# A change to a kernel

A Trainium2 kernel in raw Bass. Each change is traced through the code before it is run; then its result is given, and at the end why.

## The inputs

From the reference program:

~~~python
kernel_name = 'mk_adj_resnorm_d4_adj_r2_0cf339'
~~~

The reference program's inputs, by name, type and shape:

~~~text
x: float32 [32, 256, 128]
adj: float32 [256, 256]
L0_gnn_W1: float32 [256, 128]
L0_gnn_b1: float32 [256]
L0_gnn_g1: float32 [256]
L0_gnn_be1: float32 [256]
L0_gnn_W2: float32 [128, 256]
L0_gnn_b2: float32 [128]
L0_gnn_g2: float32 [128]
L0_gnn_be2: float32 [128]
L1_gnn_W_lin: float32 [128, 128]
L1_gnn_W_val: float32 [128, 128]
L1_gnn_a: float32 [4, 32]
L1_gnn_W_out: float32 [128, 128]
L1_gnn_src: int32 [256]
L1_gnn_dst: int32 [256]
L2_gnn_W1: float32 [128, 256]
L2_gnn_W2: float32 [256, 512]
L2_gnn_W3: float32 [512, 128]
L3_gnn_W: float32 [128, 128]
L3_gnn_a: float32 [256, 1]
~~~

## The kernel

This version passes the check below. Parts that the changes do not touch are left out, as marked.

~~~python
from contextlib import ExitStack
import concourse.bass as bass
from concourse import mybir
F32 = mybir.dt.float32
F32R = mybir.dt.float32r
I32 = mybir.dt.int32
ALU = mybir.AluOpType
ACT = mybir.ActivationFunctionType
AX_X = mybir.AxisListType.X
P = 128
B, N, D = 32, 256, 128
T = N // P
E = 256
ET = E // P
# ... lines 15 to 18 left out
GA, GB = H2A // P, H2B // P
Q = B // 2
IT = Q // 2
W = 2 * N
# ... lines 23 to 27 left out
def build(nc, x, adj, adj_t, w1_t, w2_t, bn_cols, wv_t, wq_t, a_head, wo_t, src,
          dst, edge_cols, l2w1, l2w2, l2w3, l3w, l3a, l3w_t, out):
    ctx = ExitStack()
    with ctx:
        def sb(name, shape, dt=F32, scope=ctx):
            return scope.enter_context(nc.sbuf_tensor(name, shape, dt))
        def sem(name):
            return ctx.enter_context(nc.semaphore(name))
        def hilo(name, shape, scope=ctx):
            return sb(name + "_hi", shape, F32R, scope), sb(name + "_lo", shape, F32R, scope)
        psum = ctx.enter_context(nc.psum_tensor("psum", [P, 8, 512], F32))
        def bank(k, n=1):
# ... lines 40 to 45 stand in the diff
                scope = ctx if k == len(makers) - 1 else ExitStack()
                made.append(make(scope))
                if scope is not ctx:
                    scope.close()
            return made
        ident = sb("ident", [P, P])
        ones = sb("ones", [P, P])
        iota_row = sb("iota_row", [P, N])
        iota_col = sb("iota_col", [P, T])
        adjs, wv_lo = in_turn(lambda c: sb("adjs", [P, 2, T, N], scope=c), lambda c: sb("wv_lo", [P, 2, ET, 2, D], F32R, c))
        adj_sb, adjt_sb = adjs[:, 0], adjs[:, 1]
        a_hat, wv_hi = in_turn(lambda c: hilo("a_hat", [P, T, N], c), lambda c: sb("wv_hi", [P, 2, ET, 2, D], F32R, c))
        wgt = hilo("wgt", [P, T, N])
        mask = sb("mask", [P, T, N])
        w1_raw, attn_t = in_turn(lambda c: sb("w1_raw", [P, H0], scope=c), lambda c: sb("attn_t", [P, ET, P], scope=c))
        x3_hi, (w1t, w2t, wvq) = in_turn(
            lambda c: sb("x3_hi", [P, 2, T, 2, D], F32R, c),
            lambda c: (hilo("w1t", [P, H0], c), sb("w2t", [P, H0 // P, D], scope=c), sb("wvq", [P, 2, D], scope=c)))
        wot = sb("wot", [P, D])
        head_a = sb("head_a", [P, HEADS])
        l2w1_raw, esb = in_turn(lambda c: sb("l2w1_raw", [P, H2A], scope=c), lambda c: sb("esb", [P, 2, ET, P // 2], scope=c))
        l2w1_s = hilo("l2w1_s", [P, H2A])
        l2w2_raw = sb("l2w2_raw", [P, GA, H2B])
        l2w2_s = hilo("l2w2_s", [P, GA, H2B])
        l2w3_s = sb("l2w3_s", [P, GB, D])
        l3w_s = sb("l3w_s", [P, D])
        l3wt_s = sb("l3wt_s", [P, D])
# ... lines 73 to 75 left out
        ext_lo, (sel, reset, same) = in_turn(
            lambda c: sb("ext_lo", [P, 2, 2, 2, N], F32R, c),
            lambda c: (sb("sel", [P, T, 2, E], F32R, c),
                       sb("reset", [P, 2, E], scope=c), sb("same", [P, 2, E], scope=c)))
        sel_src_t = sb("sel_src_t", [P, ET, N], F32R)
        log_a = sb("log_a", [P, E])
        scope_x = ExitStack()
        x0 = hilo("x0", [P, 2, T, 2, D], scope_x)
        scope_x.close()
# ... lines 85 to 95 stand in the diff
        picked, a_edge_done, log_ready = sem("picked"), sem("a_edge_done"), sem("log_ready")
        weights_split, wgt_ready = sem("weights_split"), sem("wgt_ready")
        bst1 = sb("bst1", [P, H0 // P, Q, 6])
        bst2 = sb("bst2", [P, Q, 6])
        bagg = sb("bagg", [P, 3, 2])
        bco = sb("bco", [P, 4, 3])
        scope_o = ExitStack()
# ... lines 103 to 109 stand in the diff
        h_stat, bn1_ready = sem("h_stat"), sem("bn1_ready")
        relu_ready, o_done, o_out = sem("relu_ready"), sem("o_done"), sem("o_out")
        o_stat, bn2_ready = sem("o_stat"), sem("bn2_ready")
        bn_chain, bn_var, bn_root, bn_eps = sem("bn_chain"), sem("bn_var"), sem("bn_root"), sem("bn_eps")
        def wait_apart(eng, own, signal, value):
            if not isinstance(value, int):
# ... lines 116 to 121 left out
        class LayerNorm:
            def __init__(self, tag, late):
# ... lines 124 to 132 left out
                self.root = sem(f"ln{tag}_root")
                self.one_stats, self.one_mean, self.one_var, self.one_root, self.one_rstd = (
                    (sem(f"ln{tag}_one_{k}") for k in ("stats", "mean", "var", "root", "rstd")) if late else [None] * 5)
# ... lines 136 to 149 left out
        def ln_var_eps(dve, p, ln):
# ... lines 151 to 153 left out
            dve.tensor_scalar(ln.v[:].rearrange("p s k -> p (s k)"), ln.ag[:].rearrange("p s k c -> p (s k) c")[:, :, 1],
                              LN_EPS, None, ALU.add).then_inc(ln.var, 1)
        def ln_power(pool, p, ln):
            pool.wait_ge(ln.var, p + 1 - ln.late)
            pool.tensor_tensor(ln.r[:].rearrange("p s k -> p (s k)"), ln.v[:].rearrange("p s k -> p (s k)"), mhalf[:],
                               ALU.pow).then_inc(ln.root, 1)
            pool.wait_ge(ln.root, p + 1 - ln.late)
            pool.tensor_tensor(ln.b[:].rearrange("p s k -> p (s k)"), ln.m[:].rearrange("p s k -> p (s k)"),
                               ln.r[:].rearrange("p s k -> p (s k)"), ALU.mult).then_inc(ln.rstd, 1)
# ... lines 163 to 167 left out
        def first_moments(dve, q, ln, shared):
# ... lines 169 to 179 left out
            dve.tensor_scalar(ln.v[:, s], ln.ag[:, s, :, 1], LN_EPS, None, ALU.add).then_inc(ln.one_var, 1)
        def first_power(pool, q, ln, shared):
# ... lines 182 to 184 left out
            if shared:
                pool.wait_ge(ln.one_root, q + 1)
                pool.tensor_tensor(ln.b[:, s], ln.m[:, s], ln.r[:, s], ALU.mult).then_inc(ln.one_rstd, 1)
# ... lines 188 to 201 left out
        def ln_root(act, p, ln):
            act.wait_ge(ln.mean, p + 1)
            act.activation(ln.v[:].rearrange("p s k -> p (s k)"), ln.ag[:].rearrange("p s k c -> p (s k) c")[:, :, 1],
                           ACT.Sqrt, bias=eps[:]).then_inc(ln.var, 1)
# ... lines 206 to 208 left out
        def ln_apply(dve, y, dst_of, p, s, ln):
            dve.wait_ge(ln.rstd, p + 1 - ln.late)
            for k in range(4):
                i = dve.tensor_scalar(dst_of(k // 2, k % 2), y(s, k // 2, k % 2), ln.ag[:, s, k, 0:1],
                                      ln.r[:, s, k:k + 1], ALU.subtract, ALU.mult)
            i.then_inc(ln.done, 1)
        def ln_scale(act, y, p, s, ln):
            act.wait_ge(ln.rstd, p + 1 - ln.late)
            for k in range(4):
                i = act.activation(y(s, k // 2, k % 2), y(s, k // 2, k % 2), ACT.Identity, bias=ln.b[:, s, k:k + 1],
                                   scale=ln.r[:, s, k:k + 1])
            i.then_inc(ln.done, 1)
        def three(pe, o, lhs, rhs, start, stop):
            pe.matmul(o, lhs[0], rhs[0], start=start, stop=False)
            pe.matmul(o, lhs[0], rhs[1], start=False, stop=False)
            return pe.matmul(o, lhs[1], rhs[0], start=False, stop=stop)
        bnt_ready, t1_done = sem("bnt_ready"), sem("t1_done")
        x1_hi, x1_lo = sem("x1_hi"), sem("x1_lo")
        x1_half_hi, x1_half_lo = sem("x1_half_hi"), sem("x1_half_lo")
# ... lines 228 to 234 stand in the diff
        xs_hi, xs_lo = sem("xs_hi"), sem("xs_lo")
        pt_done, pt_hi, pt_lo = sem("pt_done"), sem("pt_hi"), sem("pt_lo")
        h1_done, h1_hi, h1_lo = sem("h1_done"), sem("h1_hi"), sem("h1_lo")
        qt_done, qt_hi, qt_lo = sem("qt_done"), sem("qt_hi"), sem("qt_lo")
# ... lines 239 to 249 left out
        def row(p):
            return lambda s, t, j: xn[:, 2 * p + s, t, j, :]
        def last_sum(s, t, j):
            return ob[:, s, t, j, :]
        x_nat = x.rearrange("b (t n) d -> n t b d", n=P)
        out_nat = out.rearrange("b (t n) d -> n t b d", n=P)
        aggt, pt, s3 = in_turn(lambda c: hilo("aggt", [P, 2, W], c),
                               lambda c: hilo("pt", [P, 2, W], c), lambda c: hilo("s3", [P, 2, T, 2, D], c))
        x3_lo, l1 = in_turn(lambda c: sb("x3_lo", [P, 2, T, 2, D], F32R, c), lambda c: sb("l1", [P, 2, W], scope=c))
        setup1 = ExitStack()
        edge_i = sb("edge_i", [P, 2, E], I32, scope=setup1)
        edge_f = sb("edge_f", [P, 2, E], scope=setup1)
        key_row = sb("key_row", [P, E], scope=setup1)
        less = sb("less", [P, ET, E], scope=setup1)
        ecol_bc = sb("ecol_bc", [P, 2, ET, P], scope=setup1)
# ... lines 265 to 270 stand in the diff
        ext_hi = sb("ext_hi", [P, 2, 2, 2, N], F32R, late1)
        axt = sb("axt", [P, 2, W], scope=late1)
        late1.close()
        bnt = sb("bnt", [P, 2, W])
# ... lines 275 to 277 left out
        perm = sb("perm", [P, ET, E], scope=setup2)
        sorted_bc = sb("sorted_bc", [P, 2, E], scope=setup2)
        ssrc = sb("ssrc", [P, T, E], scope=setup2)
        sdst = sb("sdst", [P, T, E], scope=setup2)
        prod = sb("prod", [P, T, E], scope=setup2)
        diff = sb("diff", [P, 2, E], scope=setup2)
        sq = sb("sq", [P, T, N], scope=setup2)
        adj_dst = sb("adj_dst", [P, T, E], scope=setup2)
# ... lines 286 to 289 left out
        ecol_i = sb("ecol_i", [P, 2, ET], I32)
# ... lines 291 to 294 left out
        dinv = sb("dinv", [P, T])
        root = sb("root", [P, T])
        soft = sb("soft", [P, 2, 4, N])
# ... lines 298 to 304 left out
        hraw = sb("hraw", [P, H0 // P, Q, W], scope=scope0)
        scope0.close()
        vall = sb("vall", [P, ET, B, D])
        scope3 = ExitStack()
        g1 = sb("g1", [P, 2, 2, 2, E], scope=scope3)
        scope3.close()
        qt = hilo("qt", [P, 2, GA, W])
        h1, h2 = in_turn(lambda c: hilo("h1", [P, 2, 2, T, H2A], c), lambda c: sb("h2", [P, 2, GB, W], scope=c))
        SMALL = 4
        HALF = P // 2
        SM_STEPS, SM_EXP, SM_RESULT = 10, 5, 9
# ... lines 316 to 346 stand in the diff
                    for t in range(T):
                        sp.dma_start(out_nat[:, t, bass.ds(4 * p + 2 * s, 2), :], ob[:, s, t, :, :]).then_inc(stored[s], 16)
            def store_half(p, s, j):
                q = 2 * p + s
                sp.dma_start(out_nat[:, :, 2 * q + j, :], xn[:, q, :, j, :]).then_inc(stored[s], 16)
            for j in range(2):
                sp.wait_ge(ln1.done, 2 * IT + j + 1)
                store_half(IT - 1, 0, j)
            for s in range(2):
                sp.wait_ge(ln3.done, 2 * (IT - 2) + s + 1)
                for j in range(2):
                    store_half(IT - 2, s, j)
            for j in range(2):
                sp.wait_ge(ln1.done, 2 * IT + 2 + j + 1)
                store_half(IT - 1, 1, j)
            for s in range(2):
                sp.wait_ge(stored[s], 32 * IT)
        @block.gpsimd
        def _(pool):
            steps = [0]
            def link(ins):
                steps[0] += 1
                ins.then_inc(pc, 1)
# ... lines 370 to 379 stand in the diff
            pool.iota(iota_col[:], pattern=[[P, T]], base=0, channel_multiplier=1,
# ... lines 381 to 394 stand in the diff
            pool.tensor_scalar(key_row[:], edge_f[:, 0, :], float(E), None, ALU.mult)
            link(pool.tensor_scalar(key_col[:], ecol_f[:, 0, :], float(E), None, ALU.mult))
            pool.tensor_tensor(key_row[:], key_row[:], iota_row[:, 0:E], ALU.add)
            link(pool.tensor_tensor(key_col[:], key_col[:], iota_col[:, 0:ET], ALU.add))
# ... lines 399 to 404 stand in the diff
            for k in range(2):
                for t in range(ET):
                    i = pool.tensor_scalar(ecol_bc[:, k, t, :], ones[:], ecol_f[:, k, t:t + 1], None, ALU.mult)
            i.then_inc(edges_ranked, 1)
            pool.wait_ge(s_wts, 16 * 12)
            pairs = ((l2w1_s, l2w1_raw[:]), (l2w2_s, l2w2_raw[:]))
            for hl, raw in pairs:
                i = pool.tensor_copy(hl[0][:], raw)
            link(i)
# ... lines 414 to 420 stand in the diff
            pool.tensor_tensor(wgt[1][:], sq[:], wgt[0][:], ALU.subtract).then_inc(wgt_ready, 1)
            pool.wait_ge(sorted_out, 1)
            for t in range(T):
# ... lines 424 to 427 left out
            link(pool.memset(diff[:], 1.0))
            pool.tensor_tensor(sel[:, :, 0, :], ssrc[:], sdst[:], ALU.add)
            pool.tensor_copy(sel[:, :, 1, :], sdst[:]).then_inc(sel_ready, 1)
            pool.tensor_tensor(diff[:, 0, 1:E], sorted_bc[:, 0, 1:E], sorted_bc[:, 0, 0:E - 1], ALU.subtract)
            link(pool.tensor_tensor(diff[:, 1, 0:E - 1], sorted_bc[:, 0, 1:E], sorted_bc[:, 0, 0:E - 1], ALU.subtract))
            link(pool.tensor_scalar(same[:], diff[:], 0.0, None, ALU.is_equal))
            pool.tensor_scalar(reset[:], same[:], 1.0, BIG, ALU.subtract, ALU.mult)
# ... lines 435 to 438 left out
            pool.tensor_tensor(prod[:], adj_dst[:], ssrc[:], ALU.mult).then_inc(picked, 1)
            def split_x1(p, s, first):
# ... lines 441 to 445 left out
                pool.tensor_copy(x1s[0][:, s], xn[:, q]).then_inc(x1_hi, 1)
                wait_apart(pool, pz, x1_hi, q + 1)
                pool.tensor_tensor(x1s[1][:, s], xn[:, q], x1s[0][:, s], ALU.subtract).then_inc(x1_lo, 1)
# ... lines 449 to 470 left out
            def split_x(p, s, first):
# ... lines 472 to 476 left out
                pool.tensor_copy(xs[0][:, s], xn[:, q]).then_inc(xs_hi, 1)
                wait_apart(pool, pz, xs_hi, q + 1)
                pool.tensor_tensor(xs[1][:, s], xn[:, q], xs[0][:, s], ALU.subtract).then_inc(xs_lo, 1)
            def split_x3(p, first):
                for s in range(2):
# ... lines 482 to 485 left out
                    pool.tensor_copy(x3_hi[:, s], xn[:, q]).then_inc(x3_hi_ok, 1)
                    wait_apart(pool, pz, x3_hi_ok, q + 1)
                    pool.tensor_tensor(x3_lo[:, s], xn[:, q], x3_hi[:, s], ALU.subtract).then_inc(x3_lo_ok, 1)
# ... lines 489 to 503 left out
            pool.wait_ge(ve_out, Q // 2)
# ... lines 505 to 514 left out
            pool.wait_ge(ve_out, Q)
            pool.wait_ge(sm, 2 * SM_STEPS)
            with pool.Fori(2, IT - 2) as p:
# ... lines 518 to 523 left out
            def sixth_shift(s):
                pool.wait_ge(ln0.rstd, IT - 3 + 2 + s + 1)
                pool.tensor_tensor(ln0.b[:, s], ln0.m[:, s], ln0.r[:, s], ALU.mult).then_inc(ln0.root, 1)
# ... lines 527 to 539 left out
        @block.vector
        def _(dve):
            steps = [0]
            def link(ins):
# ... lines 544 to 572 stand in the diff
                    i = dve.bn_stats(bst1[:, k, q, :], hraw[:, k, q, :])
                i.then_inc(h_stat, 1)
            def last_stats(q, s):
                dve.wait_ge(h_done, q + 1)
                for k in range(H0 // P):
                    i = dve.bn_stats(bst1[:, k, q, :], bank(2 + 2 * s + k)[:, 0, :])
                i.then_inc(h_stat, 1)
# ... lines 580 to 604 stand in the diff
            for s in range(2):
                last_stats(Q - 2 + s, s)
            dve.wait_ge(h_stat, Q)
            cs = [0]
# ... lines 609 to 612 left out
            def coefficients(ks, stats, bias, gamma, beta, turn):
                mean, rstd, scale, shift = (bco[:, c, ks] for c in range(4))
                for n, k in enumerate(range(ks.start, ks.stop)):
# ... lines 616 to 618 left out
                if turn == 2:
                    dve.tensor_scalar(bagg[:, ks, 1], bagg[:, ks, 1], BN_EPS, None, ALU.add).then_inc(bn_eps, 1)
                bn_link(dve.tensor_tensor(mean, bagg[:, ks, 0], bias, ALU.add))
                if turn == 2:
                    dve.tensor_copy(oraw[:, Q - 1, :], bank(1)[:, 0, :]).then_inc(o_out, 1)
                bn_link(dve.tensor_tensor(shift, bias, mean, ALU.subtract))
# ... lines 625 to 627 left out
                bn_link(dve.tensor_tensor(scale, rstd, gamma, ALU.mult))
                bn_link(dve.tensor_tensor(shift, shift, scale, ALU.mult))
                return dve.tensor_tensor(shift, shift, beta, ALU.add)
            coefficients(slice(0, 2), [bst1[:, k].rearrange("p q c -> p (q c)") for k in range(2)],
# ... lines 632 to 639 left out
            with dve.Fori(0, IT - 1) as p:
# ... lines 641 to 646 left out
            dve.wait_ge(o_stat, Q)
            coefficients(slice(2, 3), [bst2[:].rearrange("p q c -> p (q c)")],
# ... lines 649 to 653 left out
                ln_var_eps(dve, p, ln)
            def apply(p, ln):
                for s in range(2):
                    ln_apply(dve, row(p), lambda t, j: row(p)(s, t, j), p, s, ln)
# ... lines 658 to 664 stand in the diff
                for s in range(2):
                    sum0_slot(p, s)
            def leaky_slot(p, s):
                dve.wait_ge(z_ready, 2 * p + s + 1)
                dve.scalar_tensor_tensor(out=l1[:, s, :], in0=z1[:, s, :], scalar=SLOPE, in1=z1[:, s, :],
                                         op0=ALU.mult, op1=ALU.max).then_inc(l_ready, 1)
# ... lines 671 to 679 left out
            def apply0(p):
                dve.wait_ge(ln0.rstd, p + 1 - ln0.late)
                for k in range(4):
                    y = row(p)(0, k // 2, k % 2)
                    i = dve.tensor_scalar(y, y, ln0.ag[:, 0, k, 0:1], ln0.r[:, 0, k:k + 1], ALU.subtract, ALU.mult)
                i.then_inc(ln0_done[0], 2)
            dve.wait_ge(o_done, Q)
# ... lines 687 to 693 left out
            def take_scores(half):
                dve.wait_ge(e_done, (half + 1) * Q // 2)
# ... lines 696 to 720 left out
            def x1_high_low(q, j):
                dve.wait_ge(x1_hi if j else x1_half_hi, q + 1)
                dve.tensor_tensor(x1s[1][:, q, :, j, :], xn[:, q, :, j, :], x1s[0][:, q, :, j, :],
                                  ALU.subtract).then_inc(x1_lo if j else x1_half_lo, 1)
            def x1_low(q):
                dve.wait_ge(x1_hi, q + 1)
                dve.tensor_tensor(x1s[1][:, q % 2], xn[:, q], x1s[0][:, q % 2], ALU.subtract).then_inc(x1_lo, 1)
# ... lines 728 to 777 left out
            def add(p, s, done, psum_bank, ln):
                q = 2 * p + s
                dve.wait_ge(done, q + 1)
                dve.tensor_tensor(xn[:, q], bank(psum_bank)[:, 0, :].rearrange("p (t j d) -> p t j d", t=T, j=2), xn[:, q],
                                  ALU.add).then_inc(ln.added, 1)
            def weighted_low(p, s):
                dve.wait_ge(wv_hi_ok, 2 * p + s + 1)
                dve.tensor_tensor(wv_lo[:, s], wv[:, s], wv_hi[:, s], ALU.subtract).then_inc(wv_lo_ok, 1)
# ... lines 786 to 791 left out
            def xs_low(q):
                dve.wait_ge(xs_hi, q + 1)
                dve.tensor_tensor(xs[1][:, q], xn[:, q], xs[0][:, q], ALU.subtract).then_inc(xs_lo, 1)
# ... lines 795 to 808 left out
            def pt_low(p, s):
                dve.wait_ge(pt_hi, 2 * p + s + 1)
                dve.tensor_tensor(pt[1][:, s, :], bank(4 + s)[:, 0, :], pt[0][:, s, :], ALU.subtract).then_inc(pt_lo, 1)
            def h1_low(p, s):
                dve.wait_ge(h1_hi, 2 * p + s + 1)
                dve.scalar_tensor_tensor(out=h1[1][:, s].rearrange("p j t f -> p (j t f)"),
                                         in0=bank(2 * s, 2).rearrange("p k c -> p (k c)"), scalar=0.0,
                                         in1=h1[0][:, s].rearrange("p j t f -> p (j t f)"),
                                         op0=ALU.max, op1=ALU.subtract).then_inc(h1_lo, 1)
            def qt_low(p, s):
                dve.wait_ge(qt_hi, 2 * p + s + 1)
                dve.tensor_tensor(qt[1][:, s], bank(2 * s, 2), qt[0][:, s], ALU.subtract).then_inc(qt_lo, 1)
            def s3_low(p, s):
                dve.wait_ge(s3_hi, 2 * p + s + 1)
                dve.tensor_tensor(s3[1][:, s], bank(s)[:, 0, :].rearrange("p (t j d) -> p t j d", t=T, j=2),
                                  s3[0][:, s], ALU.subtract).then_inc(s3_lo, 1)
# ... lines 825 to 841 left out
            def highest(p):
                dve.wait_ge(tm_done, 2 * p + 2)
                dve.wait_ge(s12_ok, 2 * p + 2)
                dve.tensor_tensor(zm[:, 0], m3[:], s12[:, :, 0, :], ALU.add).then_inc(m_step, 1)
                dve.wait_ge(m_step, 3 * p + 1)
                dve.scalar_tensor_tensor(out=zm[:, 1], in0=zm[:, 0], scalar=SLOPE, in1=zm[:, 0],
                                         op0=ALU.mult, op1=ALU.max).then_inc(m_step, 1)
                dve.wait_ge(m_step, 3 * p + 2)
                dve.tensor_scalar(zm[:, 2], zm[:, 1], -1.0, None, ALU.mult).then_inc(m_step, 1)
            def leaky3(p, s):
                dve.wait_ge(zt_ready, 2 * p + s + 1)
                z = soft[:, s].rearrange("p k n -> p (k n)")
                dve.scalar_tensor_tensor(out=z, in0=z, scalar=SLOPE, in1=z, op0=ALU.mult, op1=ALU.max).then_inc(lk_ready, 1)
            def turned_low(p, slots=(0, 1)):
                for s in slots:
                    dve.wait_ge(ext_hi_ok, 2 * p + s + 1)
                    dve.tensor_tensor(ext_lo[:, s].rearrange("p j t n -> p (j t n)"),
                                      bank(2 * s, 2).rearrange("p k c -> p (k c)"),
                                      ext_hi[:, s].rearrange("p j t n -> p (j t n)"), ALU.subtract).then_inc(ext_lo_ok, 1)
# ... lines 861 to 936 left out
            def slot_scores(p, s, c, ok):
                for k in range(4):
                    to = soft[:, s, k, 0:D] if c else wv[:, s, k // 2, k % 2, :]
# ... lines 940 to 942 left out
            def end_norm_stats(n):
# ... lines 944 to 959 left out
                dve.tensor_scalar(ln0.v[:, s], ln0.ag[:, s, :, 1], LN_EPS, None, ALU.add).then_inc(ln0.var, 1)
# ... lines 961 to 978 left out
            def end_maxima(s):
                dve.wait_ge(s2_done, 2 * L + s + 1)
                for k in L3_ORDER:
                    dve.tensor_tensor_reduce(out=soft[:, s, k, :], in0=bank(s)[:, 0, (k % 2) * N:(k % 2 + 1) * N],
                                             in1=mask[:, k // 2, :], scale=1.0, scalar=-2 * BIG, op0=ALU.add,
                                             op1=ALU.max, accum_out=m3[:, s, k:k + 1]).then_inc(tm_done, 1)
            def end_highest(s):
                dve.wait_ge(tm_done, 2 * L + 4 * s + 4)
                dve.wait_ge(own_ok, 2 + s + 1)
                dve.tensor_tensor(zm[:, 0, s], m3[:, s], s12[:, s, 0, :], ALU.add).then_inc(m_step, 1)
                dve.wait_ge(m_step, 3 * L + 3 * s + 1)
                dve.scalar_tensor_tensor(out=zm[:, 1, s], in0=zm[:, 0, s], scalar=SLOPE, in1=zm[:, 0, s],
                                         op0=ALU.mult, op1=ALU.max).then_inc(m_step, 1)
                dve.wait_ge(m_step, 3 * L + 3 * s + 2)
                dve.tensor_scalar(zm[:, 2, s], zm[:, 1, s], -1.0, None, ALU.mult).then_inc(m_step, 1)
            def end_leaky(s):
                for n, k in enumerate(L3_ORDER):
                    dve.wait_ge(zt_ready, 2 * L + 4 * s + n + 1)
                    z = soft[:, s, k, :]
                    dve.scalar_tensor_tensor(out=z, in0=z, scalar=SLOPE, in1=z, op0=ALU.mult, op1=ALU.max).then_inc(lk_ready, 1)
# ... lines 999 to 1007 left out
            def fin_norm_stats(s, j):
# ... lines 1009 to 1018 left out
                dve.tensor_scalar(ln1.v[:, s, j::2], ln1.ag[:, s, j::2, 1], LN_EPS, None, ALU.add).then_inc(ln1.var, 1)
# ... lines 1020 to 1117 left out
            for j in range(2):
                end_add(L, 1, j, 0, ri_last, ln1.added)
                fin_norm_stats(1, j)
            for j in range(2):
# ... lines 1122 to 1152 stand in the diff
            for s in range(2):
                act.wait_ge(h_stat, Q - 1 + s)
                h_raw(Q - 2 + s, s)
            act.wait_ge(edges_sorted, 1)
            act.activation(sorted_bc[:], bank(6)[:, 0, :].rearrange("p (a e) -> p a e", a=2), ACT.Copy)
            act.activation(wa[:].rearrange("p k d -> p (k d)"), bank(7)[:, 0, D:3 * D], ACT.Copy)
            act.activation(sorted_col[:], bank(7)[:, 0, 0:ET], ACT.Copy).then_inc(sorted_out, 1)
            def bn_sqrt(ks, turn):
                act.wait_ge(bn_var, turn)
                act.activation(bco[:, 1, ks], bagg[:, ks, 1], ACT.Sqrt, bias=eps[:]).then_inc(bn_root, 1)
            bn_sqrt(slice(0, 2), 1)
            act.wait_ge(bn1_ready, 1)
            with act.Fori(0, Q) as q:
                for k in range(H0 // P):
                    act.activation(hraw[:, k, q, :], hraw[:, k, q, :], ACT.Relu, bias=bco[:, 3, k:k + 1],
# ... lines 1168 to 1170 left out
            act.activation(adj_dst[:], bank(6)[:, 0, :].rearrange("p (t e) -> p t e", t=T), ACT.Copy).then_inc(adj_dst_out, 1)
            act.wait_ge(bn2_ready, 1)
            def gathered_slot(p, s):
                act.wait_ge(g_done, 2 * p + s + 1)
                act.activation(g1[:, s].rearrange("p j k e -> p j (k e)"), gathered_bank(s), ACT.Copy).then_inc(g_out, 1)
# ... lines 1176 to 1178 left out
            def projected(p, s):
                q = 2 * p + s
                act.wait_ge(z_done, q + 1)
                act.activation(z1[:, s, :], bank(2 + 2 * s)[:, 0, :], ACT.Copy).then_inc(z_ready, 1)
                act.wait_ge(ve_done, q + 1)
                act.activation(vall[:, :, bass.ds(2 * q, 2), :],
                               bank(3 + 2 * s)[:, 0, :].rearrange("p (t j d) -> p t j d", t=ET, j=2), ACT.Copy).then_inc(ve_out, 1)
# ... lines 1186 to 1191 left out
            def bn_out_slot(p, s, first):
# ... lines 1193 to 1195 left out
                act.activation(bnt[:, s, :], oraw[:, q, :], ACT.Identity, bias=bco[:, 3, 2:3], scale=bco[:, 2, 2:3]).then_inc(bnt_ready, 1)
            def x1_high(q, j):
                act.wait_ge(ln0_done[j], q + 1)
                act.activation(x1s[0][:, q, :, j, :], xn[:, q, :, j, :], ACT.Copy).then_inc(x1_hi if j else x1_half_hi, 1)
            def x1_high_both(q):
                act.wait_ge(ln0_done[q % 2], 4)
                act.wait_ge(g_done, q - 1)
                act.activation(x1s[0][:, q % 2], xn[:, q], ACT.Copy).then_inc(x1_hi, 1)
            def xs_high(q):
                act.wait_ge(ln1.done, q + 1)
                act.wait_ge(ln1.one_scaled, q + 1)
                act.activation(xs[0][:, q], xn[:, q], ACT.Copy).then_inc(xs_hi, 1)
            def edge_log():
                act.wait_ge(a_edge_done, 1)
                act.activation(log_a[:], bank(6)[:, 0, 0:E], ACT.Ln, bias=log_eps[:]).then_inc(log_ready, 1)
# ... lines 1211 to 1213 left out
            def weighted_high(p, s, first):
# ... lines 1215 to 1217 left out
                act.activation(wv_hi[:, s], wv[:, s], ACT.Copy).then_inc(wv_hi_ok, 1)
            def y1_turned(p, s, psum_bank):
                act.wait_ge(y1_done, 2 * p + s + 1)
                act.activation(y1t[:, s, :], bank(psum_bank)[:, 0, :], ACT.Copy).then_inc(y1_out, 1)
# ... lines 1222 to 1273 left out
            def pt_high(p, s):
                act.wait_ge(pt_done, 2 * p + s + 1)
                act.activation(pt[0][:, s, :], bank(4 + s)[:, 0, :], ACT.Copy).then_inc(pt_hi, 1)
# ... lines 1277 to 1280 left out
            def qt_high(p, s):
                act.wait_ge(qt_done, 2 * p + s + 1)
                act.activation(qt[0][:, s], bank(2 * s, 2), ACT.Copy).then_inc(qt_hi, 1)
# ... lines 1284 to 1286 left out
            def s3_high(p, s):
                act.wait_ge(s3_done, 2 * p + s + 1)
                act.activation(s3[0][:, s], bank(s)[:, 0, :].rearrange("p (t j d) -> p t j d", t=T, j=2),
                               ACT.Copy).then_inc(s3_hi, 1)
# ... lines 1291 to 1296 left out
            def exps(p, s):
                act.wait_ge(m_step, 3 * p + 3)
                act.wait_ge(lk_ready, 2 * p + s + 1)
                for k in range(4):
                    i = act.activation(soft[:, s, k, :], soft[:, s, k, :], ACT.Exp, bias=zm[:, 2, s, k:k + 1],
                                       accum_out=rs[:, s, k:k + 1])
                i.then_inc(ex_ready, 1)
            def turned_exps(p, s):
                act.wait_ge(exr_done, 2 * p + s + 1)
                act.activation(ext_hi[:, s].rearrange("p j t n -> p (j t n)"),
                               bank(2 * s, 2).rearrange("p k c -> p (k c)"), ACT.Copy).then_inc(ext_hi_ok, 1)
            def attended(p, s):
                act.wait_ge(ax_done, 2 * p + s + 1)
                act.activation(axt[:, s, :], bank(2 * s)[:, 0, :], ACT.Copy).then_inc(ax_out, 1)
# ... lines 1311 to 1362 left out
            def end_sums(s):
                act.wait_ge(own_ok, 2 + s + 1)
                for n, k in enumerate(L3_ORDER):
                    act.wait_ge(tm_done, 2 * L + 4 * s + n + 1)
                    act.activation(soft[:, s, k, :], soft[:, s, k, :], ACT.Identity, bias=s12[:, s, 0, k:k + 1]).then_inc(zt_ready, 1)
            def end_exps(s, j):
                act.wait_ge(m_step, 3 * L + 3 * s + 3)
                for n in (2 * j, 2 * j + 1):
                    k = L3_ORDER[n]
                    act.wait_ge(lk_ready, 2 * L + 4 * s + n + 1)
                    i = act.activation(soft[:, s, k, :], soft[:, s, k, :], ACT.Exp, bias=zm[:, 2, s, k:k + 1],
                                       accum_out=rs[:, s, k:k + 1])
                i.then_inc(ex_ready, 1)
            def end_copied(u, j, base):
# ... lines 1377 to 1379 left out
                act.activation(h2[:, u % 2, j, :], bank(base + j)[:, 0, :], ACT.Copy).then_inc(ext_hi_ok, 1)
            def end_attended(u, j, base):
                act.wait_ge(ax_done, 2 * M + 2 * u + j + 1)
                act.activation(axt[:, u % 2, j * N:(j + 1) * N], bank(base + j)[:, 0, 0:N], ACT.Copy).then_inc(ax_out, 1)
# ... lines 1384 to 1417 left out
            for u, base in ((0, 6), (1, 4)):
                for j in range(2):
                    end_copied(u, j, base)
# ... lines 1421 to 1439 left out
            for s in range(2):
                act.wait_ge(ln0.root, IT - 3 + s + 1)
                for k in range(4):
                    y = row(M)(s, k // 2, k % 2)
                    i = act.activation(y, y, ACT.Identity, bias=ln0.b[:, s, k:k + 1], scale=ln0.r[:, s, k:k + 1])
# ... lines 1445 to 1451 stand in the diff
            spin(4, 7)
            pe.wait_ge(dinv_ready, 1)
            for t in range(T):
# ... lines 1455 to 1461 stand in the diff
                    for t in range(T):
                        i = three(pe, bank(s)[:, 0, j * N:(j + 1) * N], [h[:, s, t, j, :] for h in x0],
                                  [h[:, t, :] for h in a_hat], t == 0, t == T - 1)
                i.then_inc(agg_done, 1)
            def hidden0(q, s, first):
                pe.wait_ge(agg_lo, q + 1)
                if not first:
                    pe.wait_ge(h_out, q - 1)
                for k in range(H0 // P):
# ... lines 1471 to 1478 stand in the diff
            with pe.Fori(2, IT) as p:
                for s in range(2):
                    hidden0(2 * p - 2 + s, s, False)
                    aggregate(2 * p + s, s)
            for s in range(2):
                hidden0(Q - 2 + s, s, False)
# ... lines 1485 to 1488 left out
            pe.wait_ge(s_wts, 16 * 12)
            pe.wait_ge(s_small, 16 * SMALL)
            for k in range(2):
                pe.matmul(bank(7)[:, 0, (k + 1) * D:(k + 2) * D], l3a_s[:, k:k + 1].broadcast_to([P, P]), l3wt_s[:], start=True, stop=True)
# ... lines 1493 to 1518 left out
            pe.wait_ge(o_out, Q)
# ... lines 1520 to 1548 left out
            def project(p):
                for s in range(2):
                    pe.wait_ge(g_out, 2 * p + s + 1)
                    pe.matmul(bank(2 + 2 * s)[:, 0, :], wvq[:, 1, :], g1[:, s, :, 0, :], start=True, stop=True).then_inc(z_done, 1)
# ... lines 1553 to 1762 left out
            pe.wait_ge(ln0.added, Q)
# ... lines 1764 to 1770 left out
            pe.wait_ge(z_ready, Q - 1)
            attend1(1, 1, 2)
            pe.wait_ge(ve_out, Q)
# ... lines 1774 to 1894 left out
~~~

## The check

Each version is built for the chip and then run in the instruction-level simulator with its race detector on. The run must end, and the outputs must be finite and agree with the reference within bounds. A version can fail by a data race, a semaphore race, a deadlock, NaN or inf, wrong values, a read of memory that it has not written, or a refusal by the build. The simulator fills memory that was never written with NaN and refuses most reads of bytes that still belong to an earlier tile.

## Change 1, to the kernel above

~~~diff
--- before.py
+++ after.py
@@ -40,6 +40,7 @@
             return psum[:, k:k + n, :]
         def gathered_bank(s):
             return bank(2 + 2 * s, 2)
+        first_sums = psum[:, 0:7:6, 0:N]
         def in_turn(*makers):
             made = []
             for k, make in enumerate(makers):
@@ -85,11 +86,11 @@
         keep_x = sb("keep_x", [P, Q, W])
         xn = keep_x[:].rearrange("p q (t j d) -> p q t j d", t=T, j=2)
         oraw = keep_x
-        s_adj, s_small, s_edge, s_wts = sem("in_adj"), sem("in_small"), sem("in_edge"), sem("in_weights")
+        s_adj, s_small, s_edge, s_wts = [sem(f"in_adj{t}") for t in range(T)], sem("in_small"), sem("in_edge"), sem("in_weights")
         pz = sem("constants")
         dc, pc = sem("setup_chain_vector"), sem("setup_chain_pool")
         deg_ready, deg_root, dinv_ready, dinv_spread = sem("deg_ready"), sem("deg_root"), sem("dinv_ready"), sem("dinv_spread")
-        at_ready, a_hat_ready = sem("at_ready"), sem("a_hat_ready")
+        at_ready, at_scaled, a_hat_hi, a_hat_ready = sem("at_ready"), sem("at_scaled"), sem("a_hat_hi"), sem("a_hat_ready")
         keys_compared, ranks_ready = sem("keys_compared"), sem("ranks_ready")
         edges_ranked, edges_sorted, sorted_out = sem("edges_ranked"), sem("edges_sorted"), sem("sorted_out")
         sel_ready, adj_dst_done, adj_dst_out = sem("sel_ready"), sem("adj_dst_done"), sem("adj_dst_out")
@@ -103,7 +104,8 @@
         ob = sb("ob", [P, 2, T, 2, D], scope=scope_o)
         scope_o.close()
         xin = sb("xin", [P, 2, T, 2, D])
-        x_in = [sem("x_in0"), sem("x_in1")]
+        x_in = [sem(f"x_in{k}") for k in range(4)]
+        FIRST_LOADS = 32 * (Q // 4)
         agg_done, agg_hi, agg_lo = sem("agg_done"), sem("agg_hi"), sem("agg_lo")
         x0_hi, x0_lo = sem("x0_hi"), sem("x0_lo")
         h_done, h_out = sem("h_done"), sem("h_out")
@@ -228,7 +230,6 @@
         g_done, g_out, e_done = sem("g_done"), sem("g_out"), sem("e_done")
         z_done, z_ready, l_ready = sem("z_done"), sem("z_ready"), sem("l_ready")
         ve_done, ve_out = sem("ve_done"), sem("ve_out")
-        x_in2 = [sem("x_again0"), sem("x_again1")]
         sm = sem("softmax_chain")
         sm_exp, sm_t1, sm_t2 = sem("softmax_exp"), sem("scores_turned"), sem("attn_turned")
         wv_ready, wv_hi_ok, wv_lo_ok, y1_done, y1_out, o1_done = sem("wv_ready"), sem("wv_hi_ok"), sem("wv_lo_ok"), sem("y1_done"), sem("y1_out"), sem("o1_done")
@@ -265,6 +266,7 @@
         degm = sb("degm", [P, T, N], scope=setup1)
         degc = sb("degc", [P, 3, T], scope=setup1)
         at1 = sb("at1", [P, T, N], scope=setup1)
+        off_diag = sb("off_diag", [P, T, N], scope=setup1)
         setup1.close()
         late1 = ExitStack()
         y1t = sb("y1t", [P, 2, W], scope=late1)
@@ -316,31 +318,36 @@
         block = ctx.enter_context(nc.Block())
         @block.sync
         def _(sp):
-            sp.dma_start(adj_sb, adj.rearrange("(t p) m -> p t m", p=P)).then_inc(s_adj, 16)
-            sp.dma_start(adjt_sb, adj_t.rearrange("(t p) m -> p t m", p=P)).then_inc(s_adj, 16)
-            def load_x(s, q, to):
-                sp.dma_start(xin[:, s, 0, :, :], x_nat[:, 0, bass.ds(2 * q, 2), :]).then_inc(to[s], 16)
-                sp.dma_start(xin[:, s, 1, :, :], x_nat[:, 1, bass.ds(2 * q, 2), :]).then_inc(to[s], 16)
-            load_x(0, 0, x_in)
-            load_x(1, 1, x_in)
+            for t in range(T):
+                sp.dma_start(adj_sb[:, t, :], adj[t * P:(t + 1) * P, :]).then_inc(s_adj[t], 16)
+            def first_load(q, k):
+                for t in range(T):
+                    sp.dma_start(xn[:, 4 + k, t, :, :], x_nat[:, t, bass.ds(2 * q, 2), :]).then_inc(x_in[k], 16)
+            def load_x(s, q):
+                for t in range(T):
+                    sp.dma_start(xin[:, s, t, :, :], x_nat[:, t, bass.ds(2 * q, 2), :]).then_inc(x_in[s], 16)
+            for k in range(2):
+                first_load(k, k)
             sp.dma_start(w1_raw[:], w1_t).then_inc(s_small, 16)
+            for k in range(2, 4):
+                first_load(k, k)
+            for k, v in enumerate((src, dst)):
+                sp.dma_start(edge_i[:, k, :], v.partition_broadcast(P)).then_inc(s_edge, 16)
+            sp.dma_start(ecol_i[:].rearrange("p a t -> p (a t)"), edge_cols).then_inc(s_edge, 16)
             sp.dma_start(w2t[:], w2_t.rearrange("(k p) o -> p k o", p=P)).then_inc(s_small, 16)
             sp.dma_start(bnp[:], bn_cols).then_inc(s_small, 16)
             sp.dma_start(l3a_s[:], l3a).then_inc(s_small, 16)
-            for k, v in enumerate((src, dst)):
-                sp.dma_start(edge_i[:, k, :], v.partition_broadcast(P)).then_inc(s_edge, 16)
-            sp.dma_start(ecol_i[:].rearrange("p a t -> p (a t)"), edge_cols).then_inc(s_edge, 16)
+            with sp.Fori(1, Q // 4) as g:
+                for k in range(4):
+                    sp.wait_ge(x0_lo, 4 * g + k - 3)
+                    first_load(4 * g + k, k)
+            sp.wait_ge(x0_lo, Q)
+            for s in range(2):
+                load_x(s, s)
             with sp.Fori(1, IT) as p:
                 for s in range(2):
-                    sp.wait_ge(x0_lo, 2 * p + s - 1)
-                    load_x(s, 2 * p + s, x_in)
-            sp.wait_ge(x0_lo, Q)
-            load_x(0, 0, x_in2)
-            load_x(1, 1, x_in2)
-            with sp.Fori(1, IT) as p:
-                for s in range(2):
                     sp.wait_ge(ln0.added, 2 * p + s - 1)
-                    load_x(s, 2 * p + s, x_in2)
+                    load_x(s, 2 * p + s)
             with sp.Fori(0, IT - 2) as p:
                 for s in range(2):
                     sp.wait_ge(ln3.done, 2 * p + s + 1)
@@ -370,10 +377,14 @@
                 pool.wait_ge(pc, steps[0])
             pool.memset(ident[:], 0.0).then_inc(pz, 1)
             pool.memset(ones[:], 1.0).then_inc(pz, 1)
+            pool.memset(off_diag[:], 1.0).then_inc(pz, 1)
             pool.memset(eps[:], LN_EPS).then_inc(pz, 1)
-            pool.wait_ge(pz, 3)
+            pool.wait_ge(pz, 4)
             pool.affine_select(out=ident[:], in_=ident[:], compare_op=ALU.not_equal, fill=1.0, base=0,
                                pattern=[[-1, P]], channel_multiplier=1).then_inc(pz, 1)
+            for t in range(T):
+                pool.affine_select(out=off_diag[:, t, :], in_=off_diag[:, t, :], compare_op=ALU.not_equal, fill=0.0, base=t * P,
+                                   pattern=[[-1, N]], channel_multiplier=1).then_inc(pz, 1)
             pool.memset(head_a[:], 0.0).then_inc(pz, 1)
             pool.iota(iota_row[:], pattern=[[1, N]], base=0, channel_multiplier=0,
                       allow_small_or_imprecise_dtypes=True).then_inc(pz, 1)
@@ -381,14 +392,10 @@
                       allow_small_or_imprecise_dtypes=True).then_inc(pz, 1)
             pool.memset(log_eps[:], LOG_EPS).then_inc(pz, 1)
             pool.memset(mhalf[:], -0.5).then_inc(pz, 1)
-            pool.wait_ge(pz, 9)
+            pool.wait_ge(pz, 12)
             for h in range(HEADS):
                 pool.dma_start(head_a[h * DH:(h + 1) * DH, h:h + 1],
                                a_head[h * DH:(h + 1) * DH, :]).then_inc(s_wts, 16)
-            for to, frm in ((wvq[:, 0, :], wv_t), (wvq[:, 1, :], wq_t), (wot[:], wo_t),
-                            (l2w1_raw[:], l2w1), (l2w2_raw[:], l2w2.rearrange("(k p) g -> p k g", p=P)),
-                            (l2w3_s[:], l2w3.rearrange("(k p) g -> p k g", p=P)), (l3w_s[:], l3w), (l3wt_s[:], l3w_t)):
-                pool.dma_start(to, frm).then_inc(s_wts, 16)
             pool.wait_ge(s_edge, 48)
             pool.tensor_copy(edge_f[:], edge_i[:])
             link(pool.tensor_copy(ecol_f[:], ecol_i[:]))
@@ -399,6 +406,10 @@
             for t in range(ET):
                 i = pool.tensor_scalar(less[:, t, :], key_row[:], key_col[:, t:t + 1], None, ALU.is_lt)
             i.then_inc(keys_compared, 1)
+            for to, frm in ((wvq[:, 0, :], wv_t), (wvq[:, 1, :], wq_t), (wot[:], wo_t),
+                            (l2w1_raw[:], l2w1), (l2w2_raw[:], l2w2.rearrange("(k p) g -> p k g", p=P)),
+                            (l2w3_s[:], l2w3.rearrange("(k p) g -> p k g", p=P)), (l3w_s[:], l3w), (l3wt_s[:], l3w_t)):
+                pool.dma_start(to, frm).then_inc(s_wts, 16)
             pool.wait_ge(ranks_ready, 1)
             for t in range(ET):
                 i = pool.tensor_scalar(perm[:, t, :], iota_row[:, 0:E], rank[:, t:t + 1], None, ALU.is_equal)
@@ -414,7 +425,8 @@
             for hl, raw in pairs:
                 i = pool.tensor_tensor(hl[1][:], raw, hl[0][:], ALU.subtract)
             i.then_inc(weights_split, 1)
-            pool.wait_ge(s_adj, 32)
+            for t in range(T):
+                pool.wait_ge(s_adj[t], 32)
             link(pool.tensor_tensor(sq[:], adjt_sb, adjt_sb, ALU.mult))
             link(pool.tensor_copy(wgt[0][:], sq[:]))
             pool.tensor_scalar(mask[:], adj_sb, 0.0, -BIG, ALU.is_equal, ALU.mult)
@@ -544,29 +556,30 @@
                 steps[0] += 1
                 ins.then_inc(dc, 1)
                 dve.wait_ge(dc, steps[0])
-            dve.wait_ge(pz, 4)
-            dve.wait_ge(s_adj, 32)
+            dve.wait_ge(pz, 7)
             for t in range(T):
-                blk = slice(t * P, (t + 1) * P)
-                dve.scalar_tensor_tensor(out=degm[:, t, :], in0=adj_sb[:, t, :], scalar=1.0, in1=adjt_sb[:, t, :],
-                                         op0=ALU.mult, op1=ALU.add, accum_out=degc[:, 0, t:t + 1])
-                i = dve.scalar_tensor_tensor(out=prod[:, t, blk], in0=adj_sb[:, t, blk], scalar=1.0, in1=ident[:],
+                dve.wait_ge(s_adj[t], 32)
+                i = dve.scalar_tensor_tensor(out=degm[:, t, :], in0=adj_sb[:, t, :], scalar=1.0, in1=off_diag[:, t, :],
                                              op0=ALU.mult, op1=ALU.mult, accum_out=degc[:, 1, t:t + 1])
             link(i)
-            dve.tensor_tensor(degc[:, 2, :], degc[:, 0, :], degc[:, 1, :], ALU.subtract).then_inc(deg_ready, 1)
-            dve.wait_ge(at_ready, 1)
+            dve.wait_ge(at_ready, T)
+            dve.tensor_tensor(degc[:, 2, :], degc[:, 0, :], degc[:, 1, :], ALU.add).then_inc(deg_ready, 1)
             for t in range(T):
                 blk = slice(t * P, (t + 1) * P)
                 i = dve.tensor_tensor(at1[:, t, blk], at1[:, t, blk], ident[:], ALU.add)
             link(i)
             dve.wait_ge(deg_root, 1)
             dve.reciprocal(dinv[:], root[:]).then_inc(dinv_ready, 1)
-            def x0_low(q, s):
+            def x0_low(q, k):
                 dve.wait_ge(x0_hi, q + 1)
-                dve.tensor_tensor(x0[1][:, s], xin[:, s], x0[0][:, s], ALU.subtract).then_inc(x0_lo, 1)
+                dve.tensor_tensor(x0[1][:, k % 2], xn[:, 4 + k], x0[0][:, k % 2], ALU.subtract).then_inc(x0_lo, 1)
             def agg_low(q, s):
                 dve.wait_ge(agg_hi, q + 1)
-                dve.tensor_tensor(aggt[1][:, s, :], bank(s)[:, 0, :], aggt[0][:, s, :], ALU.subtract).then_inc(agg_lo, 1)
+                if isinstance(q, int) and q == 0:
+                    dve.tensor_tensor(aggt[1][:, 0, :].rearrange("p (j n) -> p j n", j=2), first_sums,
+                                      aggt[0][:, 0, :].rearrange("p (j n) -> p j n", j=2), ALU.subtract).then_inc(agg_lo, 1)
+                else:
+                    dve.tensor_tensor(aggt[1][:, s, :], bank(s)[:, 0, :], aggt[0][:, s, :], ALU.subtract).then_inc(agg_lo, 1)
             def h_stats(q):
                 wait_apart(dve, dc, h_out, q + 1)
                 for k in range(H0 // P):
@@ -580,25 +593,30 @@
             x0_low(0, 0)
             dve.wait_ge(dinv_spread, 1)
             for t in range(T):
-                i = dve.scalar_tensor_tensor(out=at1[:, t, :], in0=at1[:, t, :], scalar=dinv[:, t:t + 1],
-                                             in1=bank(0)[:, 0, 0:N], op0=ALU.mult, op1=ALU.mult)
-            link(i)
-            link(dve.tensor_copy(a_hat[0][:], at1[:]))
-            dve.tensor_tensor(a_hat[1][:], at1[:], a_hat[0][:], ALU.subtract).then_inc(a_hat_ready, 1)
+                dve.scalar_tensor_tensor(out=at1[:, t, :], in0=at1[:, t, :], scalar=dinv[:, t:t + 1],
+                                         in1=bank(0)[:, 0, 0:N], op0=ALU.mult, op1=ALU.mult).then_inc(at_scaled, 1)
+            for t in range(T):
+                dve.wait_ge(a_hat_hi, t + 1)
+                dve.tensor_tensor(a_hat[1][:, t, :], at1[:, t, :], a_hat[0][:, t, :], ALU.subtract).then_inc(a_hat_ready, 1)
             x0_low(1, 1)
-            dve.wait_ge(s_small, 16 * SMALL)
+            dve.wait_ge(s_small, 16)
             link(dve.tensor_copy(w1t[0][:], w1_raw[:]))
             dve.tensor_tensor(w1t[1][:], w1_raw[:], w1t[0][:], ALU.subtract)
             for s in range(2):
                 agg_low(s, s)
-                x0_low(2 + s, s)
+                x0_low(2 + s, 2 + s)
+            def pass1(p, k):
+                for s in range(2):
+                    agg_low(2 * p + s, s)
+                    x0_low(2 * p + 2 + s, k + s)
+                    h_stats(2 * p - 2 + s)
+            pass1(1, 0)
             dve.wait_ge(keys_compared, 1)
             dve.tensor_reduce(rank[:], less[:], AX_X, ALU.add).then_inc(ranks_ready, 1)
-            with dve.Fori(1, IT - 1) as p:
-                for s in range(2):
-                    agg_low(2 * p + s, s)
-                    x0_low(2 * p + 2 + s, s)
-                    h_stats(2 * p - 2 + s)
+            pass1(2, 2)
+            with dve.Fori(1, (IT - 2) // 2) as g:
+                for i in range(2):
+                    pass1(2 * g + i + 1, 2 * i)
             for s in range(2):
                 agg_low(Q - 2 + s, s)
                 h_stats(Q - 4 + s)
@@ -658,7 +676,7 @@
             def sum0_slot(p, s):
                 q = 2 * p + s
                 dve.wait_ge(t1_done, q + 1)
-                dve.wait_ge(x_in2[s], 32 * (p + 1))
+                dve.wait_ge(x_in[s], FIRST_LOADS + 32 * (p + 1))
                 dve.tensor_tensor(xn[:, q], bank(s)[:, 0, :].rearrange("p (t j d) -> p t j d", t=T, j=2),
                                   xin[:, s], ALU.add).then_inc(ln0.added, 1)
             def sum0(p):
@@ -1122,31 +1140,45 @@
                 fin_norm(1, j)
         @block.scalar
         def _(act):
-            def x0_high(p, s):
-                act.wait_ge(x_in[s], 32 * (p + 1))
-                act.activation(x0[0][:, s], xin[:, s], ACT.Copy).then_inc(x0_hi, 1)
+            def x0_high(q, k):
+                act.wait_ge(x_in[k], 32 * (q + 1))
+                act.activation(x0[0][:, k % 2], xn[:, 4 + k], ACT.Copy).then_inc(x0_hi, 1)
             def agg_high(q, s):
                 act.wait_ge(agg_done, q + 1)
-                act.activation(aggt[0][:, s, :], bank(s)[:, 0, :], ACT.Copy).then_inc(agg_hi, 1)
+                if isinstance(q, int) and q == 0:
+                    act.activation(aggt[0][:, 0, :].rearrange("p (j n) -> p j n", j=2), first_sums, ACT.Copy).then_inc(agg_hi, 1)
+                else:
+                    act.activation(aggt[0][:, s, :], bank(s)[:, 0, :], ACT.Copy).then_inc(agg_hi, 1)
             def h_raw(q, s):
                 act.wait_ge(h_done, q + 1)
                 act.activation(hraw[:, :, q, :], bank(2 + 2 * s, 2), ACT.Copy).then_inc(h_out, 1)
+            for t in range(T):
+                act.dma_start(adjt_sb[:, t, :], adj_t[t * P:(t + 1) * P, :]).then_inc(s_adj[t], 16)
             act.preload_act_table_set("sqrt_and_others")
-            act.wait_ge(s_adj, 32)
-            act.activation(at1[:], adjt_sb, ACT.Copy).then_inc(at_ready, 1)
+            for t in range(T):
+                act.wait_ge(s_adj[t], 32)
+                act.activation(at1[:, t, :], adjt_sb[:, t, :], ACT.Copy, accum_out=degc[:, 0, t:t + 1]).then_inc(at_ready, 1)
+            act.wait_ge(deg_ready, 1)
+            act.wait_ge(pz, 12)
+            act.activation(root[:], degc[:, 2, :], ACT.Sqrt, bias=ones[:, 0:1]).then_inc(deg_root, 1)
             x0_high(0, 0)
-            act.wait_ge(deg_ready, 1)
-            act.wait_ge(pz, 9)
-            act.activation(root[:], degc[:, 2, :], ACT.Sqrt, bias=ones[:, 0:1]).then_inc(deg_root, 1)
+            for t in range(T):
+                act.wait_ge(at_scaled, t + 1)
+                act.activation(a_hat[0][:, t, :], at1[:, t, :], ACT.Copy).then_inc(a_hat_hi, 1)
             x0_high(0, 1)
             for s in range(2):
                 agg_high(s, s)
-                x0_high(1, s)
-            with act.Fori(1, IT - 1) as p:
+                x0_high(0, 2 + s)
+            def pass1(p, g, k):
                 for s in range(2):
                     h_raw(2 * p - 2 + s, s)
                     agg_high(2 * p + s, s)
-                    x0_high(p + 1, s)
+                    x0_high(g, k + s)
+            for i in range(2):
+                pass1(1 + i, 1, 2 * i)
+            with act.Fori(1, (IT - 2) // 2) as g:
+                for i in range(2):
+                    pass1(2 * g + i + 1, g + 1, 2 * i)
             for s in range(2):
                 h_raw(Q - 4 + s, s)
                 agg_high(Q - 2 + s, s)
@@ -1445,7 +1477,7 @@
                 i.then_inc(ln3.done, 1)
         @block.tensor
         def _(pe):
-            pe.wait_ge(pz, 9)
+            pe.wait_ge(pz, 12)
             def spin(n, psum_bank):
                 for _ in range(n):
                     pe.matmul(bank(psum_bank)[:, 0, 0:N], ident[:], iota_row[:], start=True, stop=True)
@@ -1455,7 +1487,6 @@
                 i = pe.transpose(bank(0)[:, 0, t * P:(t + 1) * P], dinv[:, t:t + 1].broadcast_to([P, P]), ident[:])
             i.then_inc(dinv_spread, 1)
             spin(4, 7)
-            pe.wait_ge(a_hat_ready, 1)
             def aggregate(q, s):
                 pe.wait_ge(x0_lo, q + 1)
                 for j in range(2):
@@ -1471,8 +1502,14 @@
                     i = three(pe, bank(2 + 2 * s + k)[:, 0, :], [h[:, k * P:(k + 1) * P] for h in w1t],
                               [h[:, s, :] for h in aggt], True, True)
                 i.then_inc(h_done, 1)
-            for s in range(2):
-                aggregate(s, s)
+            pe.wait_ge(x0_lo, 1)
+            for t in range(T):
+                pe.wait_ge(a_hat_ready, t + 1)
+                for j in range(2):
+                    i = three(pe, first_sums[:, j, :], [h[:, 0, t, j, :] for h in x0], [h[:, t, :] for h in a_hat],
+                              t == 0, t == T - 1)
+            i.then_inc(agg_done, 1)
+            aggregate(1, 1)
             for s in range(2):
                 hidden0(s, s, True)
                 aggregate(2 + s, s)
~~~

### Trace

1. Hunks in diff order.
   - `first_sums = psum[:, 0:7:6, 0:N]`: banks 0 and 6, 256 columns each.
   - `s_adj` becomes one semaphore per t. `at_scaled` and `a_hat_hi` are added.
   - `x_in` becomes four semaphores, `FIRST_LOADS = 32 * (Q // 4)` = 128, and `x_in2` goes.
   - `off_diag` [P,T,N] joins `setup1`.
   - SP: adj loads per t, `first_load` into `xn[:, 4 + k]`, and `w1_raw` moved ahead of the edge loads. `w2t`, `bnp` and `l3a_s` follow the edges.
   - Pool: `off_diag` built, `pz` counts 4 and 12, weight DMAs moved later, per-t `s_adj` waits.
   - DVE: degrees from `off_diag` and `degc[:, 0]`, split a_hat, `s_small` wait lowered to 16, pass 1 unrolled by two.
   - ACT: adj_t loads, accumulating copies, a_hat high half, pass 1 unrolled.
   - PE: first aggregate into `first_sums`.

2. Does `xn[:, 4 + k]` lie on `x0`? `scope_x` holds `x0` and closes just before `keep_x`. Each half of `x0` is 2·2·2·128·4 = 4096 bytes, so the pair takes 8192. A `keep_x` row is 512·4 = 2048 bytes, so `x0` covers rows 0 to 3. The staging rows are 4 to 7, outside it. `oraw` is the same buffer, but its contents come after the first batch norm, which needs all of pass 1.

3. Staging reuse. Round g waits `x0_lo >= 4 * g + k - 3`. For g=1, k=0 that is 1, so q=0 has been read by DVE. DVE waited `x0_hi`, so ACT has read it too. For g=3, k=3 the value is 12, meaning q=11, the previous tenant of row 7. This closes with one live round per slot.

4. `x_in` counts. ACT waits `32 * (q + 1)` with q now the round: 32 for round 0 and 128 for round 3. Each round is two DMAs, and the next is gated as in step 3, so 32 means both. The second pass starts after `x0_lo` reaches 16, when each count is 128. `sum0_slot` waits 160 for p=0 and 384 for p=7. `load_x` for p waits `ln0.added >= 2 * p + s - 1`, so one load per slot is outstanding.

5. Pass 1 indices with Q=16, IT=8. ACT makes q=0 to 3, then p=1 gives 4, 5 and p=2 gives 6, 7. The loop g=1,2 gives p=3,4,5,6, hence q=8 to 15, with rounds 2 and 3. DVE's `pass1(2 * g + i + 1, 2 * i)` matches: p=3 has k=0, p=4 has k=2. ACT overwrites `x0[0][:, k % 2]` for q only after `agg_high` for q-2 waited `agg_done`, so PE has finished with that half. The orders agree.

6. Adjacency. `s_adj[t]` receives 16 from SP and 16 from ACT, and every wait on it is for 32, the total. Degrees: sum(adj_t) plus off-diagonal sum(adj) equals the old sum(adj + adj_t) minus the diagonal. DVE waits `at_ready` T before reading `degc[:, 0]`. The `affine_select` base t·P with pattern -1 clears column n = t·P + p, the diagonal.

7. `pz` counts: four memsets, one ident, two `off_diag`, making 7, then five more, making 12. DVE's 7 and the others' 12 match a single producer engine.

8. First aggregate. Could PE overwrite bank 0 while DVE still reads the spread dinv? Both scaling instructions precede DVE's first low half, which increments `a_hat_ready`, and the Trainium skill's PSUM page says the VectorE queue is strict FIFO. The two interleaved groups lie in banks 0 and 6, so a start flag in one does not clear the other's bits. `agg_low(0)` and `agg_high(0)` read `first_sums`, and `hidden0(0)` waits `agg_lo` before bank 0 is rewritten. The edge sort's bank 6 use comes later on PE.

9. `off_diag` adds 2048 bytes inside `setup1`. The printed later tenants are written after `ranks_ready`, which DVE issues after its last read of `off_diag`. The exact offsets depend on lines 275 to 277 and 286 to 289, which are left out.

10. Deadlock from DVE running `pass1(1, 0)` before `keys_compared`? That pass needs ACT and PE only, through `h_out` and `agg_done`. Neither waits on ranks before it. No cycle appears.

11. The `s_small` wait. DVE has `dve.wait_ge(s_small, 16)`, then `link(dve.tensor_copy(w1t[0][:], w1_raw[:]))`. The increments on `s_small` are four SP DMAs: `w1_raw`, `w2t`, `bnp`, `l3a_s`, each 16, total 64. Is 16 reachable only by `w1_raw`? Between `w1_raw` and `w2t` SP issues four x loads, two edge loads and `ecol_i`, with no `sp.wait_ge` among them. The first SP wait is in the `Fori` after `l3a_s`. So all four can be in flight together.

12. Does queue order rescue it? The Trainium skill's DMA page says completion is not FIFO per issuing engine. It adds that two in-flight DMAs sharing one semaphore can satisfy a wait for the first before it has landed. For example, 15 engine increments from `w1_raw` plus one from `w2t` make 16 with one share of `w1_raw` missing.

13. Does another wait on DVE's path imply `w1_raw`? DVE has earlier waited on `pz`, `s_adj`, `at_ready`, `deg_root`, `x0_hi`, `dinv_spread` and `a_hat_hi`. These trace to adjacency, x loads and Pool setup, none of which covers `w1_raw`. SP's later `first_load` waits gate only x. The old wait of `16 * SMALL` = 64 needed every increment and had no such ambiguity.

14. Weighing. Steps 2 to 8 and 10 close, and step 9 closes as far as printed lines go. Step 11 stands: a wait for 16 of 64 on a semaphore fed by four unordered DMAs, which different increments can meet. It depends on the program's ordering rather than on data, so a race detector should see it. The unordered read of `w1_raw` is its consequence. The forecast is a semaphore race at that wait; a data race report on `w1_raw` is the nearest alternative.

Verdict before the run: it fails with a semaphore race (chance of passing: 13 in 100).

### Result

The version failed with a semaphore race.

~~~text
SemaphoreRace: DVE (I-756) waits for semaphore $102 in_small >= 16, which can be met by SP (I-58) (incremented it to 16) and also by SP (I-68) (incremented it to 64): on hardware the wait may pass after either.
~~~

## Trying a fix

Step 11: `s_small` ($102) reaches 16 at I-58 or 64 at I-68. `w1_raw` needs its own semaphore, leaving `SMALL` at 3. The lowered wait also no longer asks for `bnp`, likely read in `coefficients`, so the full `s_small` wait returns before that.

~~~diff
--- before.py
+++ after.py
@@ -107,4 +107,5 @@
         x_in = [sem(f"x_in{k}") for k in range(4)]
         FIRST_LOADS = 32 * (Q // 4)
+        w1_in = sem("in_w1")
         agg_done, agg_hi, agg_lo = sem("agg_done"), sem("agg_hi"), sem("agg_lo")
         x0_hi, x0_lo = sem("x0_hi"), sem("x0_lo")
@@ -313,5 +314,5 @@
         qt = hilo("qt", [P, 2, GA, W])
         h1, h2 = in_turn(lambda c: hilo("h1", [P, 2, 2, T, H2A], c), lambda c: sb("h2", [P, 2, GB, W], scope=c))
-        SMALL = 4
+        SMALL = 3
         HALF = P // 2
         SM_STEPS, SM_EXP, SM_RESULT = 10, 5, 9
@@ -329,5 +330,5 @@
             for k in range(2):
                 first_load(k, k)
-            sp.dma_start(w1_raw[:], w1_t).then_inc(s_small, 16)
+            sp.dma_start(w1_raw[:], w1_t).then_inc(w1_in, 16)
             for k in range(2, 4):
                 first_load(k, k)
@@ -600,5 +601,5 @@
                 dve.tensor_tensor(a_hat[1][:, t, :], at1[:, t, :], a_hat[0][:, t, :], ALU.subtract).then_inc(a_hat_ready, 1)
             x0_low(1, 1)
-            dve.wait_ge(s_small, 16)
+            dve.wait_ge(w1_in, 16)
             link(dve.tensor_copy(w1t[0][:], w1_raw[:]))
             dve.tensor_tensor(w1t[1][:], w1_raw[:], w1t[0][:], ALU.subtract)
@@ -624,4 +625,5 @@
                 last_stats(Q - 2 + s, s)
             dve.wait_ge(h_stat, Q)
+            dve.wait_ge(s_small, 16 * SMALL)
             cs = [0]
             def bn_link(ins):
~~~

One DMA now feeds `in_w1`, so 16 means that `w1_raw` has landed. The other three give `s_small` 48, which PE and DVE await in full. SP issues them before its first wait, so the added DVE wait closes no cycle. Risks are one more semaphore, a left-out wait with a literal count, and a fault elsewhere in change 1 that the race hid. The first two look small; the last weighs most. Chance of passing: 77 in 100.

The patched version passed the check.

The pass bears out the cause, since one DMA alone now feeds the semaphore that the early wait for `w1_raw` names; the patched version was not run on a chip. The patch cures the fault and keeps the early start on `w1_raw`. The second DVE wait, before `coefficients`, rests on a guess that left-out lines hold no wait that covers `bnp`. It may be redundant. No other printed place shows the slip.

## Why change 1 failed

A wait for a count names one transfer only if every increment that it does not count is ordered after the wait or after the increments that it counts. The message reports a breach of that rule: increments up to I-68's could also meet the wait for 16. The Trainium skill's DMA page says why issue order does not help: completion is not FIFO per issuing engine. Before the change DVE waited for `16 * SMALL` with `SMALL = 4`, the full total, which no subset can reach. A chip could read part of `w1_raw` too soon (not run).

The trace in hindsight. The forecast was right. Two details are false, and neither touches the verdict. Step 1 says that `w1_raw` moved ahead of the edge loads, but it already stood before them; the edge loads moved ahead of `w2t`. Step 10 says that `pass1(1, 0)` needs ACT and PE only, but ACT's `x0_high` there also waits on SP's round 1 loads; those wait only on earlier `x0_lo` increments, so there is still no cycle. Step 11 decided it; steps 12 and 13 closed the two escapes. Step 13 asked only about `w1_raw`; what now covers DVE's reads of the other small loads was left unasked. Step 9 rested in part on left-out lines for offsets, and step 8 did not test the strided two-bank `first_sums` operand; the patched version keeps `off_diag` and `first_sums`, and passes.

To carry over. When a wait is lowered from a semaphore's full total to the share of one DMA, check whether other DMAs increment that semaphore with nothing ordering them after the wait or after the increments that it counts; if so the count does not say which transfer has landed.
